# A change to a kernel

A Trainium2 kernel in raw Bass. Each change is traced through the code before it is run; then its result is given, and at the end why.

## The inputs

From the reference program:

~~~python
kernel_name = 'mk_xattn_seq_d4_seqx_r8_2e4dce'
~~~

The reference program's inputs, by name, type and shape:

~~~text
x: float32 [4, 256, 256]
ctx_2048: float32 [4, 256, 256]
mask_BxS2_bf1: bool [4, 256]
L0_xattn_ln1_w: float32 [256]
L0_xattn_ln1_b: float32 [256]
L0_xattn_ln2_w: float32 [256]
L0_xattn_ln2_b: float32 [256]
L0_xattn_maa_x: float32 [256]
L0_xattn_maa_w1: float32 [256, 160]
L0_xattn_maa_w2: float32 [5, 32, 256]
L0_xattn_maa_stack: float32 [5, 256]
L0_xattn_time_decay: float32 [256]
L0_xattn_decay_w1: float32 [256, 64]
L0_xattn_decay_w2: float32 [64, 256]
L0_xattn_faaaa: float32 [32, 8]
L0_xattn_Wr: float32 [256, 256]
L0_xattn_Wk: float32 [256, 256]
L0_xattn_Wv: float32 [256, 256]
L0_xattn_Wg: float32 [256, 256]
L0_xattn_Wo: float32 [256, 256]
L0_xattn_gn_w: float32 [256]
L0_xattn_gn_b: float32 [256]
L0_xattn_ffn_maa_k: float32 [256]
L0_xattn_ffn_maa_r: float32 [256]
L0_xattn_ffn_Wk: float32 [256, 256]
L0_xattn_ffn_Wr: float32 [256, 256]
L0_xattn_ffn_Wv: float32 [256, 256]
L1_xattn_Wq: float32 [256, 256]
L1_xattn_Wk: float32 [256, 256]
L1_xattn_Wv: float32 [256, 256]
L1_xattn_Wo: float32 [256, 256]
L1_xattn_ln_gamma: float32 [256]
L1_xattn_ln_beta: float32 [256]
L1_xattn_gate: float32 [1]
L2_xattn_ln1_w: float32 [256]
L2_xattn_ln1_b: float32 [256]
L2_xattn_ln2_w: float32 [256]
L2_xattn_ln2_b: float32 [256]
L2_xattn_maa_x: float32 [256]
L2_xattn_maa_w1: float32 [256, 160]
L2_xattn_maa_w2: float32 [5, 32, 256]
L2_xattn_maa_stack: float32 [5, 256]
L2_xattn_time_decay: float32 [256]
L2_xattn_decay_w1: float32 [256, 64]
L2_xattn_decay_w2: float32 [64, 256]
L2_xattn_faaaa: float32 [32, 8]
L2_xattn_Wr: float32 [256, 256]
L2_xattn_Wk: float32 [256, 256]
L2_xattn_Wv: float32 [256, 256]
L2_xattn_Wg: float32 [256, 256]
L2_xattn_Wo: float32 [256, 256]
L2_xattn_gn_w: float32 [256]
L2_xattn_gn_b: float32 [256]
L2_xattn_ffn_maa_k: float32 [256]
L2_xattn_ffn_maa_r: float32 [256]
L2_xattn_ffn_Wk: float32 [256, 256]
L2_xattn_ffn_Wr: float32 [256, 256]
L2_xattn_ffn_Wv: float32 [256, 256]
L3_xattn_ln1_scale: float32 [256]
L3_xattn_ln1_offset: float32 [256]
L3_xattn_wq1: float32 [256, 2048]
L3_xattn_bq1: float32 [2048]
L3_xattn_wk1: float32 [256, 2048]
L3_xattn_bk1: float32 [2048]
L3_xattn_wv1: float32 [256, 2048]
L3_xattn_bv1: float32 [2048]
L3_xattn_wo1: float32 [2048, 256]
L3_xattn_bo1: float32 [256]
L3_xattn_bias_k1: float32 [1, 1, 16, 128]
L3_xattn_bias_v1: float32 [1, 1, 16, 128]
L3_xattn_ln2_scale: float32 [256]
L3_xattn_ln2_offset: float32 [256]
L3_xattn_wq2: float32 [256, 2048]
L3_xattn_bq2: float32 [2048]
L3_xattn_wk2: float32 [256, 2048]
L3_xattn_bk2: float32 [2048]
L3_xattn_wv2: float32 [256, 2048]
L3_xattn_bv2: float32 [2048]
L3_xattn_wo2: float32 [2048, 256]
L3_xattn_bo2: float32 [256]
L3_xattn_bias_k2: float32 [1, 1, 16, 128]
L3_xattn_bias_v2: float32 [1, 1, 16, 128]
L3_xattn_ln_mlp_scale: float32 [256]
L3_xattn_ln_mlp_offset: float32 [256]
L3_xattn_w_fc1: float32 [256, 1024]
L3_xattn_b_fc1: float32 [1024]
L3_xattn_w_fc2: float32 [1024, 256]
L3_xattn_b_fc2: float32 [256]
~~~

## The kernel

This version passes the check below. Parts that the changes do not touch are left out, as marked.

~~~python
from contextlib import ExitStack
import concourse.bass as bass
from concourse import mybir
F32 = mybir.dt.float32
F32R = mybir.dt.float32r
U8 = mybir.dt.uint8
ALU = mybir.AluOpType
ACT = mybir.ActivationFunctionType
AX_X = mybir.AxisListType.X
P = 128
B, T, E = 4, 256, 256
NTOK = B * T
C = E // P
TILES = NTOK // P
HALF = 512
S = 8
# ... lines 17 to 24 left out
WK, WV, WR, WG, WO, FK, FR, FV = (DW2 + 256 + 512 * i for i in range(8))
NW = FV + 512
LN1W, LN1B, LN2W, LN2B, MAAX, STACK, TD, GNW, GNB, FMK, FMR = 0, 2, 4, 6, 8, 10, 20, 22, 24, 26, 28
UCOL = 30
# ... lines 29 to 35 left out
QUARTERS = (0, 2, 1, 3)
def build_program(nc, x_in, ctx_in, mask_in, prev_in, s0_in, const_in, wrk_in, vec_in, veca_in,
                  w1l_in, w3_in, wv_in, rows_in, bv_in, biasv_in, fc1_in, fc2_in, out):
    with ExitStack() as stack:
        def sem(name):
            return stack.enter_context(nc.semaphore(name))
# ... lines 42 to 47 left out
        VL = sb("VL", [P, TILES])
        VE = sb("VE", [P, TILES])
        CONST = sb("CONST", [P, 3, P])
        IDENT, CENTER, MEAN8 = CONST[:, 0, :], CONST[:, 1, :], CONST[:, 2, :]
        EPSC = sb("EPSC", [P, 1])
        VEC = sb("VEC", [P, 2, NV])
        VECA = sb("VECA", [P, NVA])
# ... lines 55 to 64 left out
        with ExitStack() as scope:
            AR = sb("AR", [P, 14 * 2048 + 16 + 2056], F32, scope)
            WRK = sb("WRK", [P, NW], F32, scope)
        with ExitStack() as scope:
            Q1h = sb("Q1h", [P, C, NTOK], F32R, scope)
            Q1l = sb("Q1l", [P, C, NTOK], F32R, scope)
# ... lines 71 to 85 left out
        XT1 = P1R[:, :].rearrange("p (c t) -> p c t", c=C)
        AOT = XT1
        with ExitStack() as scope:
            WQK = sb("WQK", [P, 2, E], F32, scope)
            WV3 = sb("WV3", [P, C, 2 * D3], F32, scope)
            WQKh = sb("WQKh", [P, 2, 2, E], F32R, scope)
            HF = sb("HF", [P, C, NTOK], F32, scope)
            Hh = sb("Hh", [P, C, NTOK], F32R, scope)
# ... lines 94 to 98 left out
            WQKl = sb("WQKl", [P, 2, 2, E], F32R, scope)
            WVh = sb("WVh", [P, C, 2 * D3], F32R, scope)
            WVl = sb("WVl", [P, C, 2 * D3], F32R, scope)
            Hl = sb("Hl", [P, C, NTOK], F32R, scope)
            WO3 = sb("WO3", [P, E], F32, scope)
            BV = sb("BV", [P, 2 * D3], F32, scope)
            HB = sb("HB", [P, 2, 3], F32, scope)
            WOh = sb("WOh", [P, 2, E], F32R, scope)
            WOl = sb("WOl", [P, 2, E], F32R, scope)
# ... lines 108 to 120 left out
        WOALL = KV1[:, :, :].rearrange("p k (h e) -> p (k h) e", e=E)
        AUX = W1L[:, :, :, :].rearrange("p w c e -> p (w c e)")
        BVD = AUX[:, 0:H3 * 32].rearrange("p (h k) -> p h k", h=H3)
        WAUX = [AUX[0:32, H3 * 32 + E * a:H3 * 32 + E * (a + 1)] for a in range(2)]
        with ExitStack() as scope:
            HM3 = sb("HM3", [P, C, NTOK], F32, scope)
            G3 = sb("G3", [P, FT, NTOK], F32, scope)
        FC1 = W1L[:, :, :, :].rearrange("p w c e -> p (w c e)").rearrange("p (c f) -> p c f", c=C)
        FC2 = KV1[:, 0, :].rearrange("p (f e) -> p f e", f=FT)
        def slot(i):
            at = i * 2048 + (16 if i >= 7 else 0)
            return AR[:, at:at + 2048]
        def fm(i):
            return slot(i).rearrange("p (a t) -> p a t", a=8)
        XN = AR[:, 14 * 2048 + 16:14 * 2048 + 16 + 2056].rearrange("p (a t) -> p a t", a=8)
        SX = fm(1)
        X5 = [fm(2), fm(3), fm(4)]
        KT, VT, RT, WT = (fm(i) for i in (5, 6, 7, 8))
        KS, VS, RS, WS = (fm(i) for i in (9, 10, 11, 12))
        M1 = slot(11).rearrange("p (m t) -> p m t", m=2)
# ... lines 141 to 147 stand in the diff
              for i in (0, 1)]
        AS, ATT, SQ, SD, YT = (fm(i) for i in (4, 9, 10, 11, 12))
        XK, XR, KK, KK2, RR, FT1 = (fm(i) for i in (2, 3, 4, 5, 6, 7))
        CRAW = slot(9).rearrange("p (m d) -> p m d", m=TILES)
        AT = fm(2)
        XNC = V1
        banks = [stack.enter_context(nc.psum_tensor(f"bank{i}", [P, 512], F32)) for i in range(8)]
        ld_x0, ld_x1, ld_mixes, ld_c, ld_small, ld_wrk, ld_w1l, ld_mask = (sem(n) for n in (
            "ld_x0", "ld_x1", "ld_mixes", "ld_c", "ld_small", "ld_wrk", "ld_w1l", "ld_mask"))
        eps_set, root_table, gate_done = sem("eps_set"), sem("root_table"), sem("gate_done")
        ln_stats, ln_mv, ln_root, ln_inv, ln_rows = (sem(n) for n in ("ln_stats", "ln_mv", "ln_root", "ln_inv", "ln_rows"))
        turned = sem("turned")
        x_sum = sem("x_sum")
        ct_hi, ct_lo, at_ready, k1_proj, k1_out, v1_proj, v1_ready, mask_f, mask_b = (
            sem(n) for n in ("ct_hi", "ct_lo", "at_ready", "k1_proj", "k1_out", "v1_proj",
                             "v1_ready", "mask_f", "mask_b"))
        xn_ready, sx_ready, xmix_ready, m1_ready, m1_tanh, mix_ready, mix_scaled, x5_ready = (
            sem(n) for n in ("xn_ready", "sx_ready", "xmix_ready", "m1_ready", "m1_tanh", "mix_ready",
                             "mix_scaled", "x5_ready"))
        proj_ready, proj_out, decay_e, gate_th, g_ready = (
            sem(n) for n in ("proj_ready", "proj_out", "decay_e", "gate_th", "g_ready"))
        moved = {n: sem(f"moved_{n}") for n in ("w", "k", "v", "r", "a0", "a1")}
# ... lines 170 to 177 stand in the diff
                             "fv_mul"))
        xt_ready, q1_proj, q1_hi, q1_lo, km_hi, km_lo, vm_clear, vm_ready = (
            sem(n) for n in ("xt_ready", "q1_proj", "q1_hi", "q1_lo", "km_hi", "km_lo", "vm_clear", "vm_ready"))
        sc_ready, sc_masked, sc_max, p1_ready, p1_inv, p1_scaled, p1_turned, pt_out, pv_done = (
            sem(n) for n in ("sc_ready", "sc_masked", "sc_max", "p1_ready", "p1_inv", "p1_scaled", "p1_turned",
                             "pt_out", "pv_done"))
        ao_turned, out1_ready = sem("ao_turned"), sem("out1_ready")
        ld_wqk, ld_wo3, ld_wv, ld_bv = (sem(n) for n in ("ld_wqk", "ld_wo3", "ld_wv", "ld_bv"))
        ld_wo, ld_aux, ld_bo, ld_fc1, ld_fc2, ld_bfc2 = (
            sem(n) for n in ("ld_wo", "ld_aux", "ld_bo", "ld_fc1", "ld_fc2", "ld_bfc2"))
        hb_ready = sem("hb_ready")
        h_rows, h_hi, h_lo, wqk_hi, wqk_lo, wo_hi, wo_lo, wv_hi, wv_lo, key_hi, key_lo = (
            sem(n) for n in ("h_rows", "h_hi", "h_lo", "wqk_hi", "wqk_lo", "wo_hi", "wo_lo", "wv_hi", "wv_lo",
                             "key_hi", "key_lo"))
        qk_full, qk_hi, qk_lo, v_full, v_added, v_hi, v_lo, o_full, o_added = (
            sem(n) for n in ("qk_full", "qk_hi", "qk_lo", "v_full", "v_added", "v_hi", "v_lo", "o_full",
                             "o_added"))
        s3_ready, s3_max, s3_shift, p3_ready, p3_inv, p3_scaled, p3_bias, p3_turned, pt3_hi, pt3_lo = (
            sem(n) for n in ("s3_ready", "s3_max", "s3_shift", "p3_ready", "p3_inv", "p3_scaled", "p3_bias",
                             "p3_turned", "pt3_hi", "pt3_lo"))
        c3_ready, c3_hi, c3_lo = sem("c3_ready"), sem("c3_hi"), sem("c3_lo")
        pb_clear, pb_one, aux_ready, waux_out, pb_turned, pbt_out = (
            sem(n) for n in ("pb_clear", "pb_one", "aux_ready", "waux_out", "pb_turned", "pbt_out"))
        hm_ready, fc1_ready, gelu_out, fc2_ready = (
            sem(n) for n in ("hm_ready", "fc1_ready", "gelu_out", "fc2_ready"))
        stored = sem("stored")
        block = stack.enter_context(nc.Block())
        def lnw(li, col, c):
            return VEC[:, li, col + c:col + c + 1]
# ... lines 207 to 213 left out
        def ln_normalise(dve, n, src, pairs, dst=None):
            dst = XNT if dst is None else dst
            for pair in pairs:
                t = slice(2 * pair, 2 * pair + 2)
                dve.wait_ge(ln_root, 4 * n + pair + 1)
                nc.vector.reciprocal(VE[:, t], VL[:, t]).then_inc(ln_inv, 1)
            for pair in pairs:
                dve.wait_ge(ln_inv, 4 * n + pair + 1)
                for m in (2 * pair, 2 * pair + 1):
                    nc.vector.tensor_scalar(dst[:, m, :], src[:, m, :], MV[:, m, 0:1], VE[:, m:m + 1],
                                            ALU.subtract, ALU.mult).then_inc(ln_rows, 1)
# ... lines 225 to 232 left out
        def ln_act(act, n, pairs=(0, 1, 2, 3)):
            for pair in pairs:
                t = slice(2 * pair, 2 * pair + 2)
                act.wait_ge(ln_mv, TILES * n + 2 * pair + 2)
                nc.scalar.activation(VL[:, t], MV[:, t, 1], ACT.Sqrt, bias=EPSC[:, 0:1]).then_inc(ln_root, 1)
# ... lines 238 to 242 left out
        def ln_turn(pe, n, where, halves=(0, 1)):
            for hf in halves:
                pe.wait_ge(ln_rows, TILES * n + 4 * hf + 4)
                for c in range(C):
                    turn(pe, XNT, c, hf, where)
        LOW, HIGH, SPARE = (0, 1, 2, 3), (4, 5, 6, 7), (0, 1, 2, 4)
        TURN_ORDER = [(c, hf) for hf in range(2) for c in range(C)]
# ... lines 250 to 298 left out
        def _(sp):
# ... lines 300 to 305 left out
            sp.dma_start(WRK[:, 0:DW1], wrk_in[0, :, 0:DW1]).then_inc(ld_mixes, 16)
            sp.dma_start(CRAW, ctx_in.rearrange("b (h p) d -> p (b h) d", p=P)).then_inc(ld_c, 16)
            sp.dma_start(WRK[:, DW1:NW], wrk_in[0, :, DW1:NW]).then_inc(ld_wrk, 16)
# ... lines 309 to 316 left out
            def rwkv_moves(li):
# ... lines 318 to 326 left out
                sp.wait_ge(att_out, 4 * (li + 1))
# ... lines 328 to 334 left out
            sp.dma_start(WRK[:, :], wrk_in[1]).then_inc(ld_wrk, 16)
# ... lines 336 to 378 left out
            sp.dma_start(BFC2[:, :], rows_in[2:3, :].to_broadcast([P, E])).then_inc(ld_bfc2, 16)
# ... lines 380 to 395 left out
            for pair in range(4):
                sp.wait_ge(x_sum, 22 + pair)
                sp.dma_start(out.rearrange("b (h p) d -> p (b h) d", p=P)[:, 2 * pair:2 * pair + 2, :],
                             X[:, 2 * pair:2 * pair + 2, :]).then_inc(stored, 16)
            sp.wait_ge(stored, 64)
        @block.tensor
        def _(pe):
            def proj(bank, w, col, rhs, hf, m=0, stride=E):
                for c in range(C):
                    last = nc.tensor.matmul(banks[bank][:, :], w[:, col + stride * c + P * m:col + stride * c + P * m + P],
# ... lines 406 to 418 stand in the diff
                for c, hf in TURN_ORDER:
                    turn(pe, CRAW, c, hf, HIGH)
            def context_rows():
                pe.wait_ge(ln_rows, 2 * TILES)
                for c, hf in TURN_ORDER:
                    turn(pe, XNC, c, hf, LOW)
            def audio_keys(q):
                if q == 0:
                    pe.wait_ge(ld_w1l, 16)
                pe.wait_ge(at_ready, 4)
                proj(4 + q, W1L[:, 1, :, :].rearrange("p c e -> p (c e)"), 0, AT, q % 2, q // 2).then_inc(k1_proj, 1)
            def audio_values(pair):
                pe.wait_ge(k1_out, pair + 1)
                rows(4 + pair, W1L[:, 2, :, :].rearrange("p c e -> p (c e)"), AT, pair).then_inc(v1_proj, 1)
            def bias_products(a, bank):
                pe.wait_ge(ld_wo, 16 * (a + 1))
                pe.wait_ge(ld_aux, 16 * (a + 1))
                for h in range(H3):
                    last = nc.tensor.matmul(banks[bank][0:32, 0:E], BVD[:, h, :], WOALL[:, h, :], start=(h == 0),
                                            stop=(h == H3 - 1))
                last.then_inc(aux_ready, 1)
            def rwkv(li, lns, where):
# ... lines 441 to 447 left out
                for i, q in enumerate(QUARTERS):
                    pe.wait_ge(xmix_ready, 4 * li + 2 * (q % 2) + 2)
                    proj(where[q], WRK, W1, X5[2], q % 2, q // 2).then_inc(m1_ready, 1)
                def mix(n):
                    j = MIX[n]
                    for i, q in enumerate(QUARTERS):
# ... lines 454 to 458 left out
                        nc.tensor.matmul(banks[q][:, :], WRK[:, W2 + 256 * j + P * c:W2 + 256 * j + P * c + P],
                                         M1[:, j // 4, hf * HALF:(hf + 1) * HALF], start=True,
                                         stop=True).then_inc(mix_ready, 1)
                def project(n, col):
                    for i, q in enumerate(QUARTERS):
# ... lines 464 to 468 left out
                        proj(4 + q, WRK, col, X5[n % 3], q % 2, q // 2).then_inc(proj_ready, 1)
# ... lines 470 to 476 left out
                for hf in range(2):
                    pe.wait_ge(x5_ready, 20 * li + 2 * hf + 2)
                    proj(4 + hf, WRK, DW1, X5[0], hf, 0, P).then_inc(proj_ready, 1)
                mix(2)
                pe.wait_ge(proj_out, 18 * li + 2)
                for q in QUARTERS:
                    c, hf = q // 2, q % 2
                    nc.tensor.matmul(banks[4 + q][:, :], WRK[:, DW2 + P * c:DW2 + P * c + P],
# ... lines 485 to 499 left out
                for n, k in enumerate((0, 1, 2, 3, 4, 5, "bonus", 6, 7)):
                    if k == "bonus":
                        pe.wait_ge(bonus_ready, li + 1)
                        src = T1
# ... lines 504 to 506 left out
                    for q in range(4):
                        if li == 1 and n == 0 and q == 3:
                            pe.wait_ge(waux_out, 1)
                        last = nc.tensor.matmul(banks[q][:, :], IDENT, src[:, 2 * q:2 * q + 2, :],
                                                start=(n == 0), stop=(n == 8), skip_group_check=True)
                    last.then_inc(summed, 1)
                    if k == 1:
# ... lines 514 to 517 left out
                        for kk in range(S):
                            last = nc.tensor.matmul(banks[4][:, 0:T], IDENT, RK[:, kk, :], start=(kk == 0),
# ... lines 520 to 525 left out
                    pe.wait_ge(v1_ready, 4)
                if li == 1:
                    bias_products(1, 7)
                for q in QUARTERS:
                    c, hf = q // 2, q % 2
                    if c == 0:
                        pe.wait_ge(moved[f"a{hf}"], 64 * (li + 1))
                    if q == 3 and li == 1:
                        pe.wait_ge(waux_out, 2)
                    nc.tensor.matmul(banks[4 + q][:, :], CENTER, ATT[:, 4 * c + 2 * hf:4 * c + 2 * hf + 2, :],
                                     start=True, stop=True).then_inc(centered, 1)
# ... lines 537 to 547 stand in the diff
                    if q == 0:
                        pe.wait_ge(xn_ready, 10 * li + 10)
                    proj(4 + q, WRK, FK, XK, q % 2, q // 2).then_inc(fk_ready, 1)
                for what, pair in (("r", 0), ("v", 0), ("r", 1), ("r", 2), ("v", 1), ("r", 3), ("v", 2), ("v", 3)):
                    if what == "r":
                        pe.wait_ge(xkr_ready, 8 * li + 4 + 2 * (pair // 2) + 2)
                        rows(pair, WRK[:, FR:FR + 512], XR, pair).then_inc(fr_ready, 1)
                    else:
                        pe.wait_ge(fk_pos, 4 * (li + 1))
                        pe.wait_ge(fk_sq, 4 * (li + 1))
                        rows(4 + pair, WRK[:, FV:FV + 512], KK2, pair).then_inc(fv_ready, 1)
            def unit_scores(i, j, c):
# ... lines 560 to 564 left out
                for tt in range(2):
                    qs = slice((2 * b + tt) * P, (2 * b + tt) * P + P)
                    ks = slice(b * T, (b + 1) * T)
                    for n, (q, k) in enumerate(((Q1h, KMh), (Q1h, KMl), (Q1l, KMh))):
# ... lines 569 to 581 left out
            def unit_values(i, j, c):
# ... lines 583 to 587 left out
                for ss in range(2):
                    last = nc.tensor.matmul(banks[4 + 2 * c + b // 2][:, (b % 2) * T:(b % 2 + 1) * T],
                                            VM[:, (j // 4) % 2, 2 * b + ss, :],
                                            PT1[:, g_par(j), ss, :], start=(first and b % 2 == 0 and ss == 0), stop=(ss == 1),
                                            skip_group_check=True)
                last.then_inc(pv_done, 1)
            def audio():
# ... lines 595 to 611 left out
                for c in range(C):
# ... lines 613 to 771 left out
        def _(act):
# ... lines 773 to 782 left out
            def context_rows():
                for i, (c, hf) in enumerate(TURN_ORDER):
                    act.wait_ge(turned, 8 + i + 1)
                    nc.scalar.activation(AT[:, 4 * c + 2 * hf:4 * c + 2 * hf + 2, :],
                                         banks[2 * c + hf][:, :].rearrange("p (b t) -> p b t", b=2), ACT.Identity,
                                         scale=VECA[:, G1 + c:G1 + c + 1],
                                         bias=VECA[:, B1 + c:B1 + c + 1]).then_inc(at_ready, 1)
# ... lines 790 to 796 left out
            def shifted_rows(li, n_ln, n_turn, w, b, prev, where):
# ... lines 798 to 801 left out
                for i, (c, hf) in enumerate(TURN_ORDER):
# ... lines 803 to 805 left out
                    nc.scalar.activation(XN[:, 4 * c + 2 * hf:4 * c + 2 * hf + 2, 1:T + 1],
                                         banks[where[2 * c + hf]][:, :].rearrange("p (b t) -> p b t", b=2),
                                         ACT.Identity, scale=lnw(li, w, c), bias=lnw(li, b, c)).then_inc(xn_ready, 1)
# ... lines 809 to 812 left out
            def bias_rows(a, bank):
                act.wait_ge(aux_ready, a + 1)
                nc.scalar.copy(WAUX[a], banks[bank][0:32, 0:E]).then_inc(waux_out, 1)
            def rwkv(li, lns, turns, where):
                shifted_rows(li, lns[0], turns[0], LN1W, LN1B, 1, where)
                for i, q in enumerate(QUARTERS):
# ... lines 819 to 828 left out
                for i, q in enumerate(QUARTERS):
                    act.wait_ge(proj_ready, 22 * li + 2 + i + 1)
                    take(q, WT, ACT.Exp, bias=lnw(li, TD, q // 2)).then_inc(proj_out, 1)
                for i, q in enumerate(QUARTERS):
                    act.wait_ge(proj_out, 18 * li + 2 + i + 1)
                    v = WT[:, 4 * (q // 2) + 2 * (q % 2):4 * (q // 2) + 2 * (q % 2) + 2, :]
                    nc.scalar.activation(v, v, ACT.Exp, scale=-1.0).then_inc(decay_e, 1)
                for n, dst in ((1, KT), (2, VT), (3, RT)):
                    for i, q in enumerate(QUARTERS):
                        act.wait_ge(proj_ready, 22 * li + 2 + 4 * n + i + 1)
                        take(q, dst).then_inc(proj_out, 1)
                for i, q in enumerate(QUARTERS):
                    act.wait_ge(proj_ready, 22 * li + 18 + i + 1)
                    take(q, TH, ACT.Tanh, scale=0.5).then_inc(gate_th, 1)
# ... lines 843 to 851 left out
                for k in range(S):
                    nc.scalar.activation(RK[:, k, :], RS[:, k, :], ACT.Copy,
                                         scale=VEC[:, li, UCOL + k:UCOL + k + 1]).then_inc(coef_ru, 1)
# ... lines 855 to 861 left out
                    first_state(k)
                    if k == 3:
                        act.wait_ge(coef_sum, li + 1)
                        nc.scalar.copy(CF[:, :], banks[4][:, 0:T]).then_inc(coef_ready, 1)
                for q in range(2):
                    act.wait_ge(summed, 9 * (li + 1))
                    nc.scalar.copy(AS[:, 2 * q:2 * q + 2, :],
                                   banks[q][:, :].rearrange("p (b t) -> p b t", b=2)).then_inc(att_out, 1)
                if li == 0:
                    for pair in range(4):
# ... lines 872 to 878 stand in the diff
                for i, q in enumerate(QUARTERS):
# ... lines 880 to 887 stand in the diff
                    wv_high(0)
                for i, q in enumerate(QUARTERS):
                    act.wait_ge(fk_pos, 4 * li + i + 1)
                    c, hf = q // 2, q % 2
                    sl = slice(4 * c + 2 * hf, 4 * c + 2 * hf + 2)
                    nc.scalar.activation(KK2[:, sl, :], KK[:, sl, :], ACT.Square).then_inc(fk_sq, 1)
                for pair in range(4):
                    act.wait_ge(fr_ready, 4 * li + pair + 1)
                    nc.scalar.activation(RR[:, 2 * pair:2 * pair + 2, :],
                                         banks[pair][:, :].rearrange("p (b t) -> p b t", b=2), ACT.Tanh,
                                         scale=0.5).then_inc(fr_th, 1)
            def audio():
                for i, (c, hf) in enumerate(TURN_ORDER):
# ... lines 901 to 906 left out
                def weights(i, j):
                    g = 8 * i + j
                    act.wait_ge(sc_max, g + 1)
                    for tt in range(2):
                        last = nc.scalar.activation(P1[:, j % 4, tt, :], P1[:, j % 4, tt, :], ACT.Exp,
                                                    scale=D1 ** -0.5, bias=NS1[:, g_par(j), tt:tt + 1],
# ... lines 913 to 936 left out
            nc.scalar.activation(VL[:, 0:1], EPSC[:, 0:1], ACT.Sqrt).then_inc(root_table, 1)
# ... lines 938 to 952 left out
            def take_high(I, kind, n, bank, before):
                if kind == "qk":
# ... lines 955 to 957 left out
                    if n % 2 == 0:
                        nc.scalar.activation(Q3h[:, pr, hf * HALF:(hf + 1) * HALF], banks[bank][:, :], ACT.Identity,
                                             bias=HB[:, pr, 0:1]).then_inc(qk_hi, 1)
                    else:
                        nc.scalar.activation(K3h[:, pr, 2 * hf:2 * hf + 2, 0:T],
                                             banks[bank][:, :].rearrange("p (b t) -> p b t", b=2), ACT.Identity,
                                             bias=HB[:, pr, 1:2]).then_inc(qk_hi, 1)
                elif kind == "pb":
                    act.wait_ge(pb_turned, 4 * (I // 8) + n + 1)
                    nc.scalar.copy(PBT[0:32, n * T:(n + 1) * T], banks[bank][0:32, 0:T]).then_inc(pbt_out, 1)
# ... lines 968 to 975 left out
            def weights3(I, s):
# ... lines 977 to 981 left out
                for tt in range(2):
                    nc.scalar.activation(P3[:, s % 2, tt, 0:T + 1], banks[tt][:, 0:T + 1], ACT.Exp,
                                         scale=D3 ** -0.5, bias=NS3[:, s % 2, tt:tt + 1],
# ... lines 985 to 1016 left out
            for a in range(2):
                if a == 0:
                    ln_act(act, 5, (0, 1))
                def h_row(i):
# ... lines 1021 to 1023 left out
                    nc.scalar.activation(HF[:, c, v], banks[SPARE[2 * c + hf]][:, :], ACT.Identity,
                                         scale=VECA[:, LN3 + 4 * a + c:LN3 + 4 * a + c + 1],
                                         bias=VECA[:, LN3 + 4 * a + 2 + c:LN3 + 4 * a + 3 + c]).then_inc(h_rows, 1)
# ... lines 1027 to 1059 left out
            for i, (c, hf) in enumerate(TURN_ORDER):
                act.wait_ge(turned, 36 + i + 1)
                nc.scalar.activation(HM3[:, c, hf * HALF:(hf + 1) * HALF], banks[SPARE[2 * c + hf]][:, :], ACT.Identity,
                                     scale=VECA[:, LN3 + 8 + c:LN3 + 9 + c],
                                     bias=VECA[:, LN3 + 10 + c:LN3 + 11 + c]).then_inc(hm_ready, 1)
            for n in range(2 * FT):
                hf, f = n // FT, n % FT
                act.wait_ge(fc1_ready, n + 1)
                nc.scalar.activation(G3[:, f, hf * HALF:(hf + 1) * HALF], banks[4 + n % 4][:, :], ACT.Gelu,
                                     bias=VECA[:, BFC1 + f:BFC1 + f + 1]).then_inc(gelu_out, 1)
        @block.vector
        def _(dve):
            def head_biases(H, par):
                nc.vector.tensor_scalar(HB[:, par, :], VECA[:, BQ:HMASK].rearrange("p (w h) -> p w h", w=3)
                                        [:, :, bass.ds(H, 1)], 1.0, None, ALU.mult).then_inc(hb_ready, 1)
# ... lines 1075 to 1080 left out
            def add_rows(sem_, n0, where):
                for pair in range(4):
                    dve.wait_ge(sem_, n0 + pair + 1)
                    nc.vector.tensor_tensor(X[:, 2 * pair:2 * pair + 2, :],
                                            banks[where[pair]][:, :].rearrange("p (m d) -> p m d", m=2),
                                            X[:, 2 * pair:2 * pair + 2, :], ALU.add).then_inc(x_sum, 1)
            def token_shift(li, second, first_mix):
                for i, (c, hf) in enumerate(TURN_ORDER):
                    v = slice(4 * c + 2 * hf, 4 * c + 2 * hf + 2)
# ... lines 1090 to 1094 left out
            def rwkv(li, n_ln, xs, next_ln=None):
                def maa_mix(v, c):
                    nc.vector.scalar_tensor_tensor(X5[2][:, v, :], SX[:, v, :], lnw(li, MAAX, c),
                                                   XN[:, v, 1:T + 1], ALU.mult, ALU.add).then_inc(xmix_ready, 1)
# ... lines 1099 to 1102 left out
                for n in range(5):
# ... lines 1104 to 1107 left out
                    for i, q in enumerate(QUARTERS):
                        c, hf = q // 2, q % 2
                        v = slice(4 * c + 2 * hf, 4 * c + 2 * hf + 2)
# ... lines 1111 to 1115 left out
                        nc.vector.scalar_tensor_tensor(X5[n % 3][:, v, :],
                                                       banks[q][:, :].rearrange("p (b t) -> p b t", b=2),
                                                       lnw(li, STACK + 2 * MIX[n], c), SX[:, v, :], ALU.add,
                                                       ALU.mult).then_inc(mix_scaled, 1)
                def scan(k):
                    for d in range(S):
                        nc.vector.tensor_tensor_scan(SS[k % 2][:, d, 1:T + 1], WS[:, k, :], AK[k % 2][:, d, :],
                                                     S0[:, S * k + d:S * k + d + 1], ALU.mult,
                                                     ALU.add).then_inc(scanned, 1)
# ... lines 1125 to 1127 left out
                nc.vector.tensor_tensor(AK[0], VS, KS[:, 0, :].unsqueeze(1).to_broadcast([P, S, T]),
                                        ALU.mult).then_inc(outer_dve, 1)
# ... lines 1130 to 1134 left out
                for i, q in enumerate(QUARTERS):
                    c, hf = q // 2, q % 2
                    v = slice(4 * c + 2 * hf, 4 * c + 2 * hf + 2)
                    dve.wait_ge(gate_th, 4 * li + i + 1)
                    nc.vector.scalar_tensor_tensor(G2[:, v, :], TH[:, v, :], 1.0,
                                                   banks[4 + q][:, :].rearrange("p (b t) -> p b t", b=2), ALU.add,
                                                   ALU.mult).then_inc(g_ready, 1)
                dve.wait_ge(moved["r"], 128 * (li + 1))
                dve.wait_ge(g_ready, 4 * (li + 1))
                for k in range(S):
# ... lines 1145 to 1148 left out
                    nc.vector.tensor_tensor(MK[k % 2], SS[k % 2][:, :, 0:T],
                                            RS[:, k, :].unsqueeze(1).to_broadcast([P, S, T]),
                                            ALU.mult).then_inc(read_out, 1)
                    if k + 2 < S:
                        dve.wait_ge(outer_pool, 7 * li + k + 2)
                        dve.wait_ge(read_out, 8 * li + k + 1)
                        scan(k + 2)
                for q in (2, 3):
                    dve.wait_ge(summed, 9 * (li + 1))
                    nc.vector.tensor_copy(AS[:, 2 * q:2 * q + 2, :],
                                          banks[q][:, :].rearrange("p (b t) -> p b t", b=2)).then_inc(att_out, 1)
# ... lines 1160 to 1174 stand in the diff
                    nc.vector.scalar_tensor_tensor(X[:, v, :], banks[QUARTERS[pair]][:, :].rearrange("p (m d) -> p m d", m=2),
                                                   0.5, X[:, v, :], ALU.mult, ALU.add).then_inc(x_sum, 1)
                    ln_pair(dve, n_ln, pair, xs + pair + 1)
                def key_mix(v, c):
                    nc.vector.scalar_tensor_tensor(XK[:, v, :], SX[:, v, :], lnw(li, FMK, c),
                                                   XN[:, v, 1:T + 1], ALU.mult, ALU.add).then_inc(xkr_ready, 1)
                token_shift(li, 1, key_mix)
                for c, hf in TURN_ORDER:
                    v = slice(4 * c + 2 * hf, 4 * c + 2 * hf + 2)
                    nc.vector.scalar_tensor_tensor(XR[:, v, :], SX[:, v, :], lnw(li, FMR, c),
                                                   XN[:, v, 1:T + 1], ALU.mult, ALU.add).then_inc(xkr_ready, 1)
                for i, q in enumerate(QUARTERS):
                    c, hf = q // 2, q % 2
                    v = slice(4 * c + 2 * hf, 4 * c + 2 * hf + 2)
# ... lines 1189 to 1194 left out
                for pair in range(4):
                    v = slice(2 * pair, 2 * pair + 2)
                    dve.wait_ge(fv_ready, 4 * li + pair + 1)
                    dve.wait_ge(fr_th, 4 * li + pair + 1)
                    nc.vector.scalar_tensor_tensor(FT1[:, v, :], RR[:, v, :], 1.0,
                                                   banks[4 + pair][:, :].rearrange("p (b t) -> p b t", b=2), ALU.add,
                                                   ALU.mult).then_inc(fv_mul, 1)
                    dve.wait_ge(fv_mul, 4 * li + pair + 1)
                    nc.vector.scalar_tensor_tensor(X[:, v, :], FT1[:, v, :], 0.5, X[:, v, :], ALU.mult,
                                                   ALU.add).then_inc(x_sum, 1)
                    if next_ln is not None:
                        ln_pair(dve, next_ln, pair, xs + 4 + pair + 1)
            def audio():
                dve.wait_ge(ld_mask, 16)
                nc.vector.tensor_scalar(MASKB[:, :], MU8[:, :], 1.0, -MOST_NEGATIVE, ALU.subtract,
                                        ALU.mult).then_inc(mask_f, 1)
                dve.wait_ge(mask_f, 1)
                nc.vector.tensor_scalar(MASKB[:, :], MASKB[:, :], 10.0, None, ALU.mult).then_inc(mask_b, 1)
                def values_in(h, par, c):
# ... lines 1214 to 1217 left out
                    for value, k in ((ZV[:, :, :], (h - 2) % HPC if isinstance(h, int) else h - 2 - HPC * c),
                                     (V1[:, :, bass.ds(D1 * h, D1)], h - HPC * c)):
                        nc.vector.tensor_scalar(VM[:, par, :, bass.ds(D1 * k, D1)], value, 1.0, None,
                                                ALU.mult).then_inc(vm_ready, 1)
                def keys_high(h, par, c):
                    nc.vector.tensor_scalar(KMh[:, par, :], K1[:, c, :], VECA[:, bass.ds(HMASK + h - 8 * c, 1)],
                                            None, ALU.mult).then_inc(km_hi, 1)
                def keys_low(h, par, c, hf):
                    v = slice(hf * HALF, (hf + 1) * HALF)
                    dve.wait_ge(km_hi, h + 1)
                    nc.vector.scalar_tensor_tensor(KMl[:, par, v], K1[:, c, v],
                                                   VECA[:, bass.ds(HMASK + h - 8 * c, 1)],
                                                   KMh[:, par, v].bitcast(F32), ALU.mult,
                                                   ALU.subtract).then_inc(km_lo, 1)
                def body(i, c, c_next, last=False):
                    for j in range(8):
# ... lines 1234 to 1238 left out
                        for tt in range(2):
                            nc.vector.tensor_tensor_reduce(P1[:, j % 4, tt, :],
                                                           banks[g_par(j)][:, tt * T:(tt + 1) * T],
                                                           MASKB[:, b * T:(b + 1) * T], 1.0, MOST_NEGATIVE,
                                                           ALU.add, ALU.max,
                                                           NM1[:, g_par(j), tt:tt + 1]).then_inc(sc_masked, 1)
                        dve.wait_ge(sc_masked, 2 * g + 2)
                        nc.vector.tensor_scalar(NS1[:, g_par(j), :], NM1[:, g_par(j), :], -D1 ** -0.5, None,
                                                ALU.mult).then_inc(sc_max, 1)
# ... lines 1248 to 1256 left out
                        nc.vector.reciprocal(RI1[:, g_par(j), :], RS1[:, g_par(j), :]).then_inc(p1_inv, 1)
# ... lines 1258 to 1272 left out
                for pair in range(4):
                    dve.wait_ge(out1_ready, pair + 1)
                    nc.vector.scalar_tensor_tensor(X[:, 2 * pair:2 * pair + 2, :],
                                                   banks[pair][:, :].rearrange("p (m d) -> p m d", m=2),
                                                   GT[:, 0:1], X[:, 2 * pair:2 * pair + 2, :], ALU.mult,
                                                   ALU.add).then_inc(x_sum, 1)
                    ln_pair(dve, 3, pair, 8 + pair + 1)
            nc.vector.memset(EPSC[:, :], EPS).then_inc(eps_set, 1)
# ... lines 1281 to 1286 left out
            def take_low(I, kind, n, bank, before):
# ... lines 1288 to 1303 left out
                elif kind == "v":
# ... lines 1305 to 1308 left out
                    nc.vector.tensor_tensor(V3[:, n % 2, :, :],
                                            banks[bank][:, :].rearrange("p (m d) -> p m d", m=2),
                                            BV[:, :].unsqueeze(1).to_broadcast([P, 2, 2 * D3]),
                                            ALU.add).then_inc(v_added, 1)
                else:
                    v = slice(2 * (n % 4), 2 * (n % 4) + 2)
                    dve.wait_ge(o_full, 8 * I + n + 1)
                    nc.vector.tensor_tensor(X[:, v, :], banks[bank][:, :].rearrange("p (m d) -> p m d", m=2),
                                            X[:, v, :], ALU.add).then_inc(o_added, 1)
            def row_max(I, s):
# ... lines 1319 to 1324 left out
                nc.vector.tensor_scalar(NS3[:, s % 2, :], NM3[:, s % 2, :], -D3 ** -0.5, None,
                                        ALU.mult).then_inc(s3_shift, 1)
# ... lines 1327 to 1331 left out
            def invert(I, s):
                dve.wait_ge(p3_ready, 16 * I + 2 * s + 2)
                nc.vector.reciprocal(RI3[:, s % 2, :], RS3[:, s % 2, :]).then_inc(p3_inv, 1)
            def keep_bias(I, s, a):
                b, h = s % 4, 2 * I - 16 * a + s // 4
                dve.wait_ge(p3_scaled, 16 * I + 2 * s + 2)
                nc.vector.tensor_scalar(PB[:, 2 * b:2 * b + 2, bass.ds(h, 1)], P3[:, s % 2, :, T:T + 1], 1.0,
                                        None, ALU.mult).then_inc(p3_bias, 1)
# ... lines 1340 to 1434 left out
            nc.vector.tensor_tensor(X[:, :, :], X[:, :, :], BFC2[:, :].unsqueeze(1).to_broadcast([P, TILES, E]),
                                    ALU.add).then_inc(x_sum, 1)
# ... lines 1437 to 1439 left out
        def _(pool):
            def rwkv(li):
                for n in range(5):
                    for i, q in enumerate(QUARTERS):
# ... lines 1444 to 1446 left out
                        nc.gpsimd.tensor_tensor(X5[n % 3][:, v, :], X5[n % 3][:, v, :], XN[:, v, 1:T + 1],
                                                ALU.add).then_inc(x5_ready, 1)
# ... lines 1449 to 1451 left out
                for k in range(1, S):
                    if k >= 2:
                        pool.wait_ge(scanned, 64 * li + 8 * (k - 1))
                    nc.gpsimd.tensor_tensor(AK[k % 2], VS, KS[:, k, :].unsqueeze(1).to_broadcast([P, S, T]),
                                            ALU.mult).then_inc(outer_pool, 1)
                    if k == 3:
                        pool.wait_ge(coef_ru, S * (li + 1))
                        nc.gpsimd.tensor_tensor(RK, RK, KS, ALU.mult).then_inc(coef_rk, 1)
                    if k == 6:
                        pool.wait_ge(coef_ready, li + 1)
                        nc.gpsimd.tensor_tensor(T1, VS, CF[:, :].unsqueeze(1).to_broadcast([P, S, T]),
                                                ALU.mult).then_inc(bonus_ready, 1)
            def audio():
# ... lines 1465 to 1467 left out
                def scale(i, j):
                    pool.wait_ge(p1_inv, 8 * i + j + 1)
                    nc.gpsimd.tensor_tensor(P1[:, j % 4, :, :], P1[:, j % 4, :, :],
                                            RI1[:, g_par(j), :].unsqueeze(2).to_broadcast([P, 2, T]),
                                            ALU.mult).then_inc(p1_scaled, 1)
# ... lines 1473 to 1495 left out
            def scale(I, s):
                pool.wait_ge(p3_inv, 8 * I + s + 1)
                for tt in range(2):
                    nc.gpsimd.tensor_tensor(P3[:, s % 2, tt, 0:T + 1], P3[:, s % 2, tt, 0:T + 1],
                                            RI3[:, s % 2, tt:tt + 1].to_broadcast([P, T + 1]),
                                            ALU.mult).then_inc(p3_scaled, 1)
# ... lines 1502 to 1592 left out
~~~

## The check

Each version is built for the chip and then run in the instruction-level simulator with its race detector on. The run must end, and the outputs must be finite and agree with the reference within bounds. A version can fail by a data race, a semaphore race, a deadlock, NaN or inf, wrong values, a read of memory that it has not written, or a refusal by the build. The simulator fills memory that was never written with NaN and refuses most reads of bytes that still belong to an earlier tile.

## Change 1, to the kernel above

~~~diff
--- before.py
+++ after.py
@@ -141,7 +141,7 @@
         DT = slot(13)[:, 0:NTOK]
         TH = fm(0)
         G2 = fm(13)
-        RK, T1 = fm(4), fm(3)
+        RK, T1, GB = fm(4), fm(3), fm(3)
         AK = [fm(1), fm(14)]
         MK = [fm(8), fm(0)]
         SS = [AR[:, 5 * 2048 + 2056 * i:5 * 2048 + 2056 * (i + 1)].rearrange("p (d t) -> p d t", d=S)
@@ -170,8 +170,8 @@
         coef_ru, coef_rk, coef_sum, coef_ready, bonus_ready, state0, outer_dve, outer_pool, scanned, read_out, summed = (
             sem(n) for n in ("coef_ru", "coef_rk", "coef_sum", "coef_ready", "bonus_ready", "state0", "outer_dve", "outer_pool",
                              "scanned", "read_out", "summed"))
-        att_out, centered, squared, gvar, gdev, ginv, gnorm, y_ready, wo_ready = (
-            sem(n) for n in ("att_out", "centered", "squared", "gvar", "gdev", "ginv", "gnorm", "y_ready",
+        att_out, centered, squared, gvar, glog, ginv, gate_offset, gscaled, y_ready, wo_ready = (
+            sem(n) for n in ("att_out", "centered", "squared", "gvar", "glog", "ginv", "gate_offset", "gscaled", "y_ready",
                              "wo_ready"))
         xkr_ready, fk_ready, fk_pos, fk_sq, fr_ready, fr_th, fv_ready, fv_mul = (
             sem(n) for n in ("xkr_ready", "fk_ready", "fk_pos", "fk_sq", "fr_ready", "fr_th", "fv_ready",
@@ -406,13 +406,16 @@
                                             rhs[:, 4 * c + 2 * hf:4 * c + 2 * hf + 2, :], start=(c == 0),
                                             stop=(c == C - 1))
                 return last
-            def rows(bank, w, rhs, pair):
+            def rows(bank, w, rhs, pair, part=None):
                 for k in range(2):
                     m = 2 * pair + k
                     for c in range(C):
                         last = nc.tensor.matmul(banks[bank][:, k * E:(k + 1) * E],
                                                 rhs[:, 4 * c + m // 2, (m % 2) * P:(m % 2) * P + P],
-                                                w[:, c * E:(c + 1) * E], start=(c == 0), stop=(c == C - 1))
+                                                w[:, c * E:(c + 1) * E],
+                                                start=(c == 0 if part is None else part + k + c == 0),
+                                                stop=(c == C - 1 and part != 0),
+                                                skip_group_check=part is not None)
                 return last
             def context():
                 pe.wait_ge(ld_c, 16)
@@ -537,11 +540,15 @@
                 for i, q in enumerate(QUARTERS):
                     c, hf = q // 2, q % 2
                     pe.wait_ge(squared, 4 * li + i + 1)
-                    nc.tensor.matmul(banks[q][:, :], MEAN8, SQ[:, 4 * c + 2 * hf:4 * c + 2 * hf + 2, :],
+                    pe.wait_ge(gscaled, 4 * li + i + 1)
+                    nc.tensor.matmul(banks[4 + q][:, :], MEAN8, SQ[:, 4 * c + 2 * hf:4 * c + 2 * hf + 2, :],
                                      start=True, stop=True).then_inc(gvar, 1)
                 for pair in range(4):
+                    pe.wait_ge(gate_offset, 4 * li + 2 * (pair // 2) + 2)
+                    rows(QUARTERS[pair], WRK[:, WO:WO + 512], GB, pair, part=0)
+                for pair in range(4):
                     pe.wait_ge(y_ready, 4 * li + 2 * (pair // 2) + 2)
-                    rows(QUARTERS[pair], WRK[:, WO:WO + 512], YT, pair).then_inc(wo_ready, 1)
+                    rows(QUARTERS[pair], WRK[:, WO:WO + 512], YT, pair, part=1).then_inc(wo_ready, 1)
                 ln_turn(pe, lns[1], HIGH)
                 for q in QUARTERS:
                     pe.wait_ge(xkr_ready, 8 * li + 2 * (q % 2) + 2)
@@ -872,7 +879,7 @@
                         audio_values(pair)
                 else:
                     bias_rows(1, 7)
-                nc.scalar.activation(VL[:, 0:1], EPSC[:, 0:1], ACT.Sqrt)
+                nc.scalar.activation(VL[:, 0:1], EPSC[:, 0:1], ACT.Ln)
                 for i, q in enumerate(QUARTERS):
                     act.wait_ge(centered, 4 * li + i + 1)
                     take(q, SQ, ACT.Square).then_inc(squared, 1)
@@ -880,8 +887,13 @@
                     c, hf = q // 2, q % 2
                     v = slice(4 * c + 2 * hf, 4 * c + 2 * hf + 2)
                     act.wait_ge(gvar, 4 * li + i + 1)
-                    nc.scalar.activation(SD[:, v, :], banks[q][:, :].rearrange("p (b t) -> p b t", b=2), ACT.Sqrt,
-                                         bias=EPSC[:, 0:1]).then_inc(gdev, 1)
+                    nc.scalar.activation(SD[:, v, :], banks[4 + q][:, :].rearrange("p (b t) -> p b t", b=2), ACT.Ln,
+                                         bias=EPSC[:, 0:1]).then_inc(glog, 1)
+                for i, q in enumerate(QUARTERS):
+                    c, hf = q // 2, q % 2
+                    v = slice(4 * c + 2 * hf, 4 * c + 2 * hf + 2)
+                    act.wait_ge(glog, 4 * li + i + 1)
+                    nc.scalar.activation(SD[:, v, :], SD[:, v, :], ACT.Exp, scale=-0.5).then_inc(ginv, 1)
                 shifted_rows(li, lns[1], turns[1], LN2W, LN2B, 0, HIGH)
                 if li == 1:
                     qk_high(0, 0)
@@ -1160,15 +1172,21 @@
                 for i, q in enumerate(QUARTERS):
                     c, hf = q // 2, q % 2
                     v = slice(4 * c + 2 * hf, 4 * c + 2 * hf + 2)
-                    dve.wait_ge(gdev, 4 * li + i + 1)
-                    nc.vector.reciprocal(SD[:, v, :], SD[:, v, :]).then_inc(ginv, 1)
+                    nc.vector.tensor_scalar(GB[:, v, :], G2[:, v, :], lnw(li, GNB, c), None,
+                                            ALU.mult).then_inc(gate_offset, 1)
+                for i, q in enumerate(QUARTERS):
+                    c, hf = q // 2, q % 2
+                    v = slice(4 * c + 2 * hf, 4 * c + 2 * hf + 2)
+                    dve.wait_ge(centered, 4 * li + i + 1)
+                    nc.vector.scalar_tensor_tensor(YT[:, v, :], banks[4 + q][:, :].rearrange("p (b t) -> p b t", b=2),
+                                                   lnw(li, GNW, c), G2[:, v, :], ALU.mult,
+                                                   ALU.mult).then_inc(gscaled, 1)
+                for i, q in enumerate(QUARTERS):
+                    c, hf = q // 2, q % 2
+                    v = slice(4 * c + 2 * hf, 4 * c + 2 * hf + 2)
+                    dve.wait_ge(gscaled, 4 * li + i + 1)
                     dve.wait_ge(ginv, 4 * li + i + 1)
-                    nc.vector.scalar_tensor_tensor(YT[:, v, :], banks[4 + q][:, :].rearrange("p (b t) -> p b t", b=2),
-                                                   lnw(li, GNW, c), SD[:, v, :], ALU.mult,
-                                                   ALU.mult).then_inc(gnorm, 1)
-                    dve.wait_ge(gnorm, 4 * li + i + 1)
-                    nc.vector.scalar_tensor_tensor(YT[:, v, :], YT[:, v, :], lnw(li, GNB, c), G2[:, v, :], ALU.add,
-                                                   ALU.mult).then_inc(y_ready, 1)
+                    nc.vector.tensor_tensor(YT[:, v, :], YT[:, v, :], SD[:, v, :], ALU.mult).then_inc(y_ready, 1)
                 for pair in range(4):
                     v = slice(2 * pair, 2 * pair + 2)
                     dve.wait_ge(wo_ready, 4 * li + pair + 1)
~~~

### Trace

1. The diff in order.
   - `GB` is a new name for `fm(3)`, beside `T1`.
   - Semaphores `gdev` and `gnorm` go; `glog`, `gate_offset` and `gscaled` arrive.
   - `rows` gains `part`, which changes the start and stop flags.
   - The MEAN8 matmul moves from `banks[q]` to `banks[4 + q]` and gains a `gscaled` wait. An extra `rows` pass over `GB` goes to banks 0, 2, 1, 3.
   - On ACT the table warm-up becomes `Ln`. `SD` becomes Ln, then Exp with scale -0.5.
   - DVE makes `GB`, makes `YT` from the centered bank, then multiplies by `SD`.

2. Arithmetic. The old value was `(cent*GNW*inv + GNB)*G2`. The new pair is `GB = G2*GNB` and `YT = cent*GNW*G2*inv`, both sent through WO and summed. The map is linear, so the sum is the same, and the 0.5 in the X update stands. exp(-0.5·ln(var+eps)) equals 1/sqrt(var+eps). The argument is a mean of squares plus EPS, hence positive. The warm-up writes ln(EPS), which is finite, into VL column 0, the same cell as before.

3. Flags in `rows`. For part 0, `part + k + c == 0` holds only at k=0, c=0, so one start clears the bank's bits. k=0, c=1 accumulates on columns 0..255. k=1, c=0 finds clear bits on columns 256..511 and overwrites, then c=1 adds. For part 1 nothing starts and all four matmuls add. Does another write fall between the parts? For pairs 0..3 the banks are 0, 2, 1, 3, and the printed PE code puts nothing else there before part 1. The Trainium skill's PSUM page states this rule of clearing and accumulating. With `part=None` the flags are the old ones.

4. Who wrote or read `fm(3)` before `GB`? Pool writes `T1`, and PE reads it in the bonus matmul. DVE has passed `summed >= 9*(li+1)`, whose ninth increment follows the bonus pass, so that read is over. G2 comes from DVE and `g_ready >= 4*(li+1)` was awaited earlier. Later `XR`, also `fm(3)`, is written after the four `wo_ready` waits. Those increments follow all part 0 matmuls in PE order. The slot is closed.

5. Counts for `GB`. `gate_offset` at li=0 rises in the order q=0, 2, 1, 3. Pairs 0 and 1 wait for 2 and read token blocks 4c+0 and 4c+1, which are hf 0. Pairs 2 and 3 wait for 4 and read hf 1. At li=1 the thresholds are 6 and 8. `y_ready` has the same form.

6. Banks 0..3 before part 0. The last readers are the copies to `AS`, with q 0, 1 on ACT and 2, 3 on DVE, each incrementing `att_out`. SP waits for `att_out` 4*(li+1), and PE waits for `moved["a0"]` and `moved["a1"]` before the centered matmuls. That reaches all four reads.

7. Banks 4..7 under the in-place variance. MEAN8 overwrites the centered result in `banks[4 + q]`. Its readers are the Square, counted by `squared`, and the new DVE product, counted by `gscaled`. PE waits for both at 4*li+i+1: values 1 to 4, then 5 to 8. The overwrite is ordered after both.

8. Does `ln_turn(..., HIGH)` overwrite those banks before Ln reads them? hf 0 writes banks 4 and 6 after `ln_rows` for pairs 0 and 1. That chain goes back through `wo_ready`, `y_ready` 2, `ginv` 2 and `glog` 2, covering q=0 and q=2. hf 1 depends on `glog` 4. The reads are complete in both cases.

9. `SD` and `YT` chains. ACT waits for `glog` before rewriting `SD` with Exp. DVE waits for `ginv` before reading it, and for its own `gscaled` before rereading `YT`. Slot 12 was `WS`, and slot 11 was `RS`. Their DVE readers finish before `summed` 9, since PE consumed their products. DVE's two-tensor ops take one PSUM operand and one SBUF operand, or two SBUF operands starting at partition 0, so the operands are legal.

10. Deadlock check. DVE's `gate_offset` loop has no wait of its own. `gscaled` and `squared` need only `centered`, then follow gvar, glog, ginv, y_ready and wo_ready. No wait points backwards.

11. What ordered the two readers of the centered bank? Formerly DVE read `banks[4 + q]` after `ginv`, which followed `gdev`, `gvar` and `squared`, so ACT's Square was finished. Now, for i=0 (q=0, bank 4), ACT has `act.wait_ge(centered, 4 * li + i + 1)` and then `take(q, SQ, ACT.Square)`. DVE has `dve.wait_ge(centered, 4 * li + i + 1)` and then reads `banks[4 + q]`. Both pass at `centered` = 1 at li=0.

12. Does anything else separate them? The DVE `gate_offset` loop before it signals only PE, and ACT waits for nothing from DVE there. `gscaled` is awaited by PE and by DVE itself, never by ACT's Square. DVE's product does not wait for `squared`. The same holds for i=1 (bank 6), i=2 (bank 5) and i=3 (bank 7, `centered` 4), and at li=1 with 5 to 8. Both reads cover all 128 partitions and 512 columns.

13. Is a pair of reads harmless? For these ACT and DVE reads it would be, were the values in SBUF. The Trainium skill's PSUM page says ScalarE and VectorE on one bank and quadrant together raise a collision, reads against reads included, with wrong data for the readers. The other printed pairs of ACT and DVE readers on one bank are ordered: DVE's gate product waits for `gate_th`. Whether the check's detector counts read against read is not settled by the code. Timing may also keep the reads apart, since DVE first does four products of 512 columns, though nothing enforces it.

14. Weighing. The flags, slot 3 reuse, in-place variance and counts all close. The open place is the unordered ACT and DVE read of banks 4 to 7 after `centered`. It is a PSUM bank conflict by the chip's rule, present in both layers. The forecast is a bank conflict report, with a sizeable chance that a detector looking only for writes lets it through.

Verdict before the run: it fails with a data race (chance of passing: 45 in 100).

### Result

The version failed with a data race.

~~~text
PsumBankConflict: PSUM bank conflict (core 0): Activation READ(bank4) and the earlier DVE READ(bank4) both use PSUM bank 4, partitions 0-31, and nothing orders them: the earlier instruction is DVE instruction #173 and engine Activation is only synchronized with DVE instructions through #168.
Prior Instruction I-6339 : DVE TensorScalarPtr wait:S[centered]>=1 out=[dt.float32@AR_set+24592:[[30744, 128], [1, 512]]] in=[dt.float32@bank4_set:[[512, 128], [1, 512]], dt.float32@VEC_set+22:[[76, 128], [1, 1]], dt.float32@AR_set+26640:[[30744, 128], [1, 512]]] op0=AluOpType.mult reverse0=False op1=AluOpType.mult reverse1=False apply_transpose=False is_tensor_scalar_addr=False is_scalar_tensor_tensor=True is_tensor_tensor_scan=False negate_second_output=False  update:S[gscaled]++1
Current Instruction I-4686 : ACT Activation wait:S[centered]>=1 out=[dt.float32@AR_set+20496:[[30744, 128], [1, 512]]] in=[dt.float32@bank4_set:[[512, 128], [1, 512]], 0, 1, 0] func=ActivationFunctionType.Square  update:S[squared]++1
~~~

## Trying a fix

Steps 11 to 13 found it: ACT's Square (I-4686) and DVE's product (I-6339) both read bank 4 after `centered>=1`, unordered. The product must follow the Square. Waiting for `squared` supplies that and implies `centered`, while keeping the early gate product.

~~~diff
--- before.py
+++ after.py
@@ -1178,5 +1178,5 @@
                     c, hf = q // 2, q % 2
                     v = slice(4 * c + 2 * hf, 4 * c + 2 * hf + 2)
-                    dve.wait_ge(centered, 4 * li + i + 1)
+                    dve.wait_ge(squared, 4 * li + i + 1)
                     nc.vector.scalar_tensor_tensor(YT[:, v, :], banks[4 + q][:, :].rearrange("p (b t) -> p b t", b=2),
                                                    lnw(li, GNW, c), G2[:, v, :], ALU.mult,
~~~

ACT finishes the Square on bank 4 + q before `squared` reaches 4*li+i+1, so DVE's read follows it for all four banks and both layers. Square waits only for `centered`, so no cycle arises, and PE still awaits both readers before MEAN8. The remaining risk is a fault hidden so far: the split accumulation over `part`, slot reuse through left-out lines, or the bounds with Ln and Exp. The printed counts close, so passing is likely. Chance of passing: 86 in 100.

The patched version passed the check.

The pass confirms that waiting for `squared` gives the two reads an order the check accepts, and that the split product through `part` and the Ln and Exp path stay within bounds; the patched version was not run on a chip. It cures the fault and keeps the change whole. It gives up the overlap of the Square and the DVE product on one bank. The printed lines show no other place to mend.

## Why change 1 failed

The rule comes from the PSUM page of the Trainium skill: ScalarE and VectorE must not access one bank and quadrant at the same time, two reads included. A shared wait on the CENTER matmul puts each reader after the write, but neither reader after the other.

In the passing kernel DVE waited for `ginv` before reading the bank; that followed `gdev`, `gvar` and `squared`.

On a chip the outputs can be wrong if the reads overlap: the skill reports PSUM_COLLISION and mostly wrong data for colliding readers. The overlap itself was not run on a chip.

The trace in hindsight. The forecast was right, by the real cause. Step 11 decided it by setting the two waits on `centered` side by side; step 12, which shows that no other semaphore separates the reads, and step 13, which brings the rule for reads against reads, hold too. The result settles the doubt in steps 13 and 14 whether the check counts two reads: it does. It also answers the timing remark in step 13: an ordering is required, whatever the `gate_offset` products do first. Step 4 leaves out an earlier use of `fm(3)`, as `X5[1]`; the check reported no fault there. Step 6 rests partly on the left-out SP move lines, and step 8 on the left-out body of `turn`. The pass of the patched version showed no second fault.

To carry over. When a change moves an access to a PSUM bank, list every access of the other engines to the same bank and quadrant, reads too, and find the chain of waits that orders each pair; a shared wait on the producing matmul orders neither reader against the other.
